# A change to a kernel

A Trainium2 kernel in raw Bass. Each change is traced through the code before it is run; then its result is given, and at the end why.

## The inputs

The reference program's inputs, by name, type and shape:

~~~text
x: float32 [384, 1024]
src: int32 [12288]
dst: int32 [12288]
edge_type_5: int32 [12288]
L0_gnn_edge_type_weights: float32 [4]
L0_gnn_wq: float32 [1024, 1024]
L0_gnn_bq: float32 [1024]
L0_gnn_wk: float32 [1024, 1024]
L0_gnn_bk: float32 [1024]
L0_gnn_wv: float32 [1024, 1024]
L0_gnn_bv: float32 [1024]
L0_gnn_wiq: float32 [1024, 1024]
L0_gnn_biq: float32 [1024]
L0_gnn_wik: float32 [1024, 1024]
L0_gnn_bik: float32 [1024]
L0_gnn_wiv: float32 [1024, 1024]
L0_gnn_biv: float32 [1024]
L0_gnn_wo: float32 [1024, 1024]
L0_gnn_bo: float32 [1024]
L0_mix_wq: float32 [1024, 1024]
L0_mix_wk: float32 [1024, 1024]
L0_mix_wv: float32 [1024, 1024]
L0_mix_wo: float32 [1024, 1024]
L0_mix_bo: float32 [1024]
L0_ffn_expert_sel: float32 [32, 1024]
L0_ffn_keys: float32 [32, 1024, 512]
L0_ffn_values: float32 [32, 512, 1024]
~~~

## The kernel

This version passes the check below. Parts that the changes do not touch are left out, as marked.

~~~python
from contextlib import ExitStack
import concourse.bass as bass
from concourse import mybir
F32 = mybir.dt.float32
FR = mybir.dt.float32r
F16 = mybir.dt.float16
BF = mybir.dt.bfloat16
I32 = mybir.dt.int32
U32 = mybir.dt.uint32
ACT = mybir.ActivationFunctionType
ALU = mybir.AluOpType
AX_X = mybir.AxisListType.X
P = 128
N = 384
NT = N // P
D = 1024
DC = D // P
H = 16
HD = D // H
E = 12288
EC = E // P
LAYERS = EC // 2
GROUPS = [0, 3, 1, 4, 2, 5]
GROUP = 16
FAR_EDGE = 1048576.0
NE = 32
ES = 512
EF = ES // P
TOPK = 4
HALF = 512
LANES = 64
SHARE = 32
WHOLE = NE // 2
FIXED = 8
LATE = NE - 4
SHARES_MAX = 44
TURNS_MAX = 1 + (SHARES_MAX + 3) // 4
SEATS = LATE + 4 * TURNS_MAX + 4
SLOTS = WHOLE + TURNS_MAX + 2
FAR = 4096.0
NOBODY = 2048.0
NEG = -1.0e30
EPS_LN = 1e-5
EPS_MIX = 1e-6
RAW = 4
SUB = 4
RING = 16
PTS = 4
PAIRS = H // 2
EARLY = 8
STEPS = PAIRS * NT
XRING = 19
BLOCK = 4
LEAD = 3
BIAS_PIECES = 4
TABLE_AT = 6
GATE_PARTS = 3
MAGIC = 0x5F3759DF - 0x40000000 - 0x400000
PROJ = [("mq", "F"), ("mk", "T"), ("mv", "T"), ("v", "F"), ("mo", "T"), ("q", "F"), ("v2", "T"),
        ("k", "F"), ("q2", "F"), ("k2", "F"), ("o", "T")]
CHUNKS = 4 * len(PROJ)
SUBS = 2 * CHUNKS
COLS = ["bq", "bk", "bv", "biq", "bik"]
CONSTS_AT = [("ident", P), ("after", P), ("ones", P), ("pair", P), ("iota", N), ("layer", EC), ("own", 2 * NT), ("first", NE)]
N_CONST = 4
N_ROWS = 3
# ... lines 67 to 71 left out
    jobs, bank, signalled, sub, at = {}, 0, 0, 0, 0
# ... lines 73 to 92 left out
def gps_layer_kernel(nc, x, edges, etw, W, cols, rows, selT, keys, values, C, xt_dram, out):
# ... lines 94 to 96 left out
    with ctx:
        def sb(name, shape, dt):
            return ctx.enter_context(nc.sbuf_tensor(name, shape, dt))
        def sem(name):
            return ctx.enter_context(nc.semaphore(name))
        arena0 = (nc.sbuf_base + 31) // 32 * 32
        arena = sb("arena", [P, 3 * 6144 + 3 * 3072 + 32 + NT * N + D + 16 * D], F32)
        def at(name, shape, dt, off):
            return nc.alloc_sbuf_tensor_at(name, shape, dt, offset=arena0 + off)
        KB = 1024
        A0, A1, A2, F0, F1, F2 = 0, 24 * KB, 48 * KB, 72 * KB, 84 * KB, 96 * KB
        MASK = 108 * KB + 128
        BIV = MASK + NT * N * 4
        RAW_AT = BIV + 4 * KB
        WHL_AT = RAW_AT + 32 * KB
# ... lines 112 to 143 left out
        at_place, before = list(range(XRING)), {}
# ... lines 145 to 150 left out
        hT = [at(f"hT{p}", [P, EF, P], F32, (A2 + 20 * KB, late_table + 2 * KB)[p]) for p in range(2)]
# ... lines 152 to 154 left out
        hsb = at("hsb", [P, ES], F32, A2 + 22 * KB)
# ... lines 156 to 158 left out
        gates = at("gates", [P, NT, NE], F32, route)
# ... lines 160 to 173 left out
        tabf = at("tabf", [P, SLOTS], F32, late_table)
# ... lines 175 to 180 left out
        m8 = at("m8", [P, NT, 8], F32, late_table + 256)
# ... lines 182 to 200 left out
        plane = [nc.dram_tensor(f"plane{k}", (N * N, 1), F32).ap() for k in range(2)]
        key_dram = nc.dram_tensor("key_dram", (E, 1), F32).ap()
        plane_rows = [p.rearrange("(t p m) o -> p t (m o)", p=P, m=N) for p in plane]
        ident, after, ones = cst["ident"], cst["after"], cst["ones"]
# ... lines 205 to 223 left out
        banks = ctx.enter_context(nc.psum_tensor("ps", [P, 8, 512], F32))
        ps = [banks[:, b, :] for b in range(8)]
# ... lines 226 to 231 left out
        s_spent = sem("s_spent")
# ... lines 233 to 304 left out
        s_g = [sem("s_g0"), sem("s_g1")]
        s_xT = sem("s_xT")
        s_xa = sem("s_xa")
        s_xd = sem("s_xd")
        s_h = sem("s_h")
        s_hT = sem("s_hT")
        s_he = sem("s_he")
        s_yh = sem("s_yh")
        s_yl = sem("s_yl")
        s_place = sem("s_place")
        s_put = sem("s_put")
        s_add = sem("s_add")
        s_out = sem("s_out")
        s_rv_a = sem("s_rv_a")
        att_units = H * NT
        def nth_split(s):
            return s + 1
        def normed_by(u):
            hp, k = u // 6, u % 6
            return "DVE" if k == 5 else "ACT" if k == 2 and hp % 2 == 0 else "POOL"
        def nth_normed(u):
            return sum(normed_by(v) == normed_by(u) for v in range(u + 1))
        def score_bank(u):
            return u % 4 if u < EARLY else (1, 0, 2, 4, 5, 3)[u % 6]
        def turn_bank(u):
            return ((0, 2, 4, 7, 5, 6) if u < 6 else (1, 0, 4, 5, 6, 3) if u < 6 * (PAIRS - 1) else (6, 3, 4, 5, 6, 3))[u % 6]
        elu_banks = []
        def head_rows(side):
            return slice(HD * side, HD * side + HD)
        def exps(act, u):
            act.wait_ge(s_m, u + 1)
            nc.scalar.activation(sm[:, u % RING, :], sm[:, u % RING, :], ACT.Exp, scale=-1.0, bias=mx[:, 1, u:u + 1],
                                 accum_out=mx[:, 2, u:u + 1]).then_inc(s_e, 1)
        def normed_act(act, u):
            act.wait_ge(s_rv_a, u // 2 + 1)
            nc.scalar.activation(sm[:, u % RING, :], sm[:, u % RING, :], ACT.Copy, scale=mx[:, 3, u:u + 1]).then_inc(s_pa, 1)
        def attention_act(act, split_out):
            def turned_even(hp, k):
                u = 6 * hp + k
                act.wait_ge(s_t, u + 1)
                if hp >= 2:
                    act.wait_ge(s_pv, hp - 1)
                nc.scalar.activation(pT[:, 2 * (hp % 2), :, k // 2 * P:(k // 2 + 1) * P],
                                     ps[turn_bank(u)][:, 0:N].rearrange("p (c n) -> p c n", n=P), ACT.Copy).then_inc(s_pt, 1)
            def pair_hi(hp):
                act.wait_ge(s_pv, hp + 1)
                nc.scalar.activation(mbh[:, hp, :], ps[7][:, 0:N], ACT.Copy).then_inc(s_oh_hi, 1)
            for u in (EARLY - 2, EARLY - 1):
                exps(act, u)
# ... lines 354 to 374 left out
        def edge_values(link):
            typ = ef[:, 2, :]
            link(nc.vector.tensor_scalar(code[:, :], typ, 0.0, w4[:, 4, 0:1], ALU.is_equal, ALU.mult))
            for k in range(1, 4):
                link(nc.vector.tensor_scalar(junk[:, 0:EC], typ, float(k), w4[:, 4, k:k + 1], ALU.is_equal, ALU.mult))
                link(nc.vector.tensor_tensor(code[:, :], code[:, :], junk[:, 0:EC], ALU.add))
        def masked(dve, u):
            dve.wait_ge(s_s, u + 1)
            if u >= RING:
                dve.wait_ge(s_t, u - RING + 1)
            nc.vector.tensor_tensor_reduce(out=sm[:, u % RING, :], in0=ps[score_bank(u)][:, 0:N], in1=mask[:, u // 2 % NT, :],
                                           scale=-float(HD) ** -0.5, scalar=3.0e38, op0=ALU.add, op1=ALU.min, accum_out=mx[:, 1, u:u + 1])\
                .then_inc(s_m, 1)
        def inverse(dve, i):
            dve.wait_ge(s_e, 2 * i + 2)
            nc.vector.reciprocal(mx[:, 3, 2 * i:2 * i + 2], mx[:, 2, 2 * i:2 * i + 2]).then_inc(s_rv_a, 1)
        def normed(dve, u):
            dve.wait_ge(s_rv_a, u // 2 + 1)
            nc.vector.tensor_scalar(sm[:, u % RING, :], sm[:, u % RING, :], mx[:, 3, u:u + 1], None, ALU.mult).then_inc(s_pd, 1)
        def attention_dve(dve, split_out):
            def turned_odd(hp, k):
                u = 6 * hp + k
                dve.wait_ge(s_t, u + 1)
                if hp >= 2:
                    dve.wait_ge(s_pv, hp - 1)
                nc.vector.tensor_copy(pT[:, 2 * (hp % 2) + 1, :, k // 2 * P:(k // 2 + 1) * P],
                                      ps[turn_bank(u)][:, 0:N].rearrange("p (c n) -> p c n", n=P)).then_inc(s_pto, 1)
            def pair_lo(hp):
                dve.wait_ge(s_oh_hi, hp + 1)
                nc.vector.tensor_tensor(mbl[:, hp, :], ps[7][:, 0:N], mbh[:, hp, :].bitcast(F32), ALU.subtract).then_inc(s_o, 1)
# ... lines 405 to 432 left out
        def attention_pool(pool):
            for i in range(STEPS):
                pool.wait_ge(s_rv_a, i + 1)
                for u in (2 * i, 2 * i + 1):
                    if normed_by(u) != "POOL":
                        continue
                    nc.gpsimd.tensor_scalar(sm[:, u % RING, :], sm[:, u % RING, :], mx[:, 3, u:u + 1], None, ALU.mult).then_inc(s_p, 1)
# ... lines 440 to 483 left out
            def turn(u):
                pe.wait_ge({"DVE": s_pd, "ACT": s_pa, "POOL": s_p}[normed_by(u)], nth_normed(u))
                bank_turned(u)
                for c in range(NT):
                    last = nc.tensor.transpose(ps[turn_bank(u)][:, c * P:(c + 1) * P], sm[:, u % RING, c * P:(c + 1) * P], ident[:, :])
                last.then_inc(s_t, 1)
            def values_of(hp):
                pe.wait_ge(s_pt, NT * hp + NT)
                pe.wait_ge(s_pto, NT * hp + NT)
                if hp >= 1:
                    pe.wait_ge(s_o, hp)
                for c in range(NT):
                    for side in range(2):
                        h = 2 * hp + side
                        last = nc.tensor.matmul(ps[7][head_rows(side), 0:N], v2[:, c, h * HD:(h + 1) * HD], pT[:, h % PTS, c, :],
                                                start=(c == 0), stop=(c == NT - 1))
                last.then_inc(s_pv, 1)
# ... lines 501 to 522 left out
        def bank_filled(eng, j, b):
            if b == j["banks"] - 1 and j["sub_end"] > j["sub"]:
                eng.wait_ge(s_used, j["sub_end"])
            else:
                eng.wait_ge(s_bank, j["signals"] + b + 1)
        def split_early(name):
            k = order.index(name)
            return k + 1 == len(order) or jobs[order[k + 1]]["kind"] is not None
        def load_done(c):
            return 16 * (c // RAW + 1)
        def ring_landed(c, j):
            return 16 * (loads_before[c] + 1) + 16 * j + (16 if at_place[c] >= XRING - 2 else 0)
        def spent(c):
            return before[c] // 2 + 1
        def keys_at(s):
            return 8 * s - 4 if s >= 2 else 8 * s
        def values_at(s):
            return 8 * s + 8 if s == 1 or 2 <= s < WHOLE - 1 else 4 if s == 0 else 8 * WHOLE - 4
        put_banks, end_banks = (6, 7, 4, 5, 6, 7), (6, 7, 0, 1, 6, 7)
        share_keys, share_values = [8 * WHOLE - 20 + n for n in (0, 1, 8, 9)], [8 * WHOLE - 8 + n for n in (0, 1, 4, 5)]
        turn_banks, part_banks, logit_banks = [(3, 7), (0, 1), (2, 3)], (4, 7, 4), (5, 7, 7)
        o1_done = jobs["o1"]["first"] + 1
        @block.sync
        def _(sp):
# ... lines 547 to 550 left out
            for c in range(CHUNKS):
# ... lines 552 to 555 left out
                if c == RAW + 1:
                    for to, n in ((bo_b, "bo"), (mbo_b, "mbo"), (biv_b, "biv")):
                        sp.dma_start(to[:, :], rows[n].to_broadcast([P, D])).then_inc(s_rows, 16)
            def expert_chunks(src_ap, first_seat, c):
                e = [sp.value_load(slotx[0:1, q:q + 1], min_val=0, max_val=NE - 1) for q in (first_seat, first_seat + 1)]
                for half in range(2):
                    for side in range(2):
                        n = c + 2 * half + side
                        sp.wait_ge(s_spent, spent(n))
                        sp.dma_start(ring[at_place[n]], src_ap[bass.ds(e[side], 1), half].rearrange("a p k n -> p (a k) n"))\
                            .then_inc(s_ring[at_place[n]], 16)
            ahead = [src_ap[2 * s + side, half] for src_ap, s in ((keys, 0), (values, 0), (keys, 1), (keys, 2), (values, 1), (keys, 3))
                     for half in range(2) for side in range(2)]
            def half_chunk(c, h):
                ks = slice(2 * h, 2 * h + 2)
                sp.dma_start(ring[at_place[c]][:, ks, :], ahead[c][:, ks, :]).then_inc(s_ring[at_place[c]], 16)
            for c, chunk in enumerate(ahead):
                if c in (0, 4):
                    sp.wait_ge(s_lo, nth_split(2 * (CHUNKS - RAW + c // 4) + 1))
# ... lines 575 to 600 left out
                elif c >= XRING:
                    sp.wait_ge(s_spent, spent(c))
                sp.dma_start(ring[at_place[c]], chunk).then_inc(s_ring[at_place[c]], 16)
            sp.wait_ge(s_slots, 1)
# ... lines 605 to 645 left out
            def rows_of_keys(k):
                g = GROUP * GROUPS[k]
                pool.dma_start(key_rows[k % 3][:, :], key_dram[g * P:(g + GROUP) * P, :].rearrange("e o -> o e").to_broadcast([P, GROUP * P]))\
                    .then_inc(s_rowk[k % 3], 16)
# ... lines 650 to 698 left out
            def pool_wait(s, value):
                pool.wait_ge(s, value)
                pool.sem_inc(s_seen, 1)
            def gather(s, p, count):
                nc.gpsimd.tensor_copy(gcol[p][:, :], gidx[:, bass.ds(s, 1)]).then_inc(s_pch, 1)
                pool_wait(s_pch, count)
                nc.gpsimd.indirect_dma_start(xg, None, xt_dram, bass.IndirectOffsetOnAxis(gcol[p][:, :].bitcast(U32), 0),
                                             bounds_check=N - 1, oob_is_err=False).then_inc(s_g[p], 16)
            def row_out(t):
                pool.wait_ge(s_xt, (1, 2, 4)[t])
                pool.dma_start(xt_dram[t * P:(t + 1) * P, :], xt[:, t, :]).then_inc(s_xtd[t], 16)
# ... lines 710 to 736 left out
        def _(act):
# ... lines 738 to 747 left out
            def link(ins):
                chain[0] += 1
                ins.then_inc(s_ach, 1)
                act.wait_ge(s_ach, chain[0])
            def split(upto):
                for s in range(done[0], min(upto, SUBS)):
                    c = s // 2
                    act.wait_ge(s_load[c % RAW], load_done(c))
                    if s >= SUB:
                        act.wait_ge(s_used, s - SUB + 1)
                    nc.scalar.activation(wh[:, s % SUB], raw[:, c % RAW, 2 * (s % 2):2 * (s % 2) + 2, :], ACT.Copy)\
                        .then_inc(s_hi, 1)
                done[0] = max(done[0], min(upto, SUBS))
            def bank_of(j, b):
                return ps[4 * j["set"] + b]
# ... lines 763 to 772 left out
            for name in order:
# ... lines 774 to 794 left out
                for b in range(j["banks"]):
# ... lines 796 to 816 left out
                    elif base in ("mq", "mk"):
# ... lines 818 to 822 left out
                        link(nc.scalar.activation(t, pb[:, 0:width], ACT.Relu, scale=-1.0))
                        nc.scalar.activation(t, t, ACT.Exp, scale=-1.0).then_inc(s_ahi, 1)
                        elu_banks.append(j["first"] + b)
            def turned_rows(t, half):
                act.wait_ge(s_xtt, 2 * t + half + 1)
                nc.scalar.activation(xtT[:, 4 * half:4 * half + 4, t * P:(t + 1) * P],
                                     ps[turn_banks[t][half]][:, :].rearrange("p (c t) -> p c t", t=P), ACT.Copy).then_inc(s_xtc, 1)
            def parts_out(t):
                act.wait_ge(s_part, t + 1)
                nc.scalar.activation(parts[t][:, :], ps[part_banks[t]][:, 0:P], ACT.Copy).then_inc(s_parted, 1)
            def gate_exp(t):
                act.wait_ge(s_r, t + 1)
                nc.scalar.activation(gates[:, t, :], ps[logit_banks[t]][:, NE * (t % 2):NE * (t % 2) + NE], ACT.Exp, scale=-1.0).then_inc(s_ra, 1)
            for half in range(2):
                turned_rows(0, half)
# ... lines 838 to 847 left out
            for half in range(2):
                act.wait_ge(s_first, half + 1)
                nc.scalar.activation(xgT[0][:, 4 * half:4 * half + 4, :], x_halves[half], ACT.Copy).then_inc(s_xa, 1)
            act.wait_ge(s_token, 1)
            act.wait_ge(s_in, 1)
            for t in range(NT):
                nc.scalar.activation(slot1h_h[:, t, :, :], inslot_h[:, t, :, :], ACT.Copy, scale=token[:, t:t + 1]).then_inc(s_1s, 1)
            def x_evict(s, p):
                act.wait_ge(s_xT, s)
                nc.scalar.activation(xgT[p][:, 0:4, :], x_halves[0], ACT.Copy).then_inc(s_xa, 1)
            def h_evict(s, gate=None, shared=False):
                if shared:
                    act.wait_ge(s_spent, 4 * s + 2)
                else:
                    act.wait_ge(s_spent, (2, 6)[s] if isinstance(s, int) and s < 2 else 4 * s)
                nc.scalar.activation(hsb[:, :], ps[0][:, :], ACT.Relu, scale=tabf[:, bass.ds(s, 1)] if gate is None else gate).then_inc(s_h, 1)
            def hT_evict(s, p):
                act.wait_ge(s_hT, s + 1)
                nc.scalar.activation(hT[p][:, :, :], ps[1][:, :].rearrange("p (c t) -> p c t", t=P), ACT.Copy).then_inc(s_he, 1)
            def y_hi(s, v, first=False, after_last=0):
                act.wait_ge(s_spent, 3 + v if first else 4 * s + 5 + v - after_last)
                if not first:
                    act.wait_ge(s_put, 6 * s - 3 + 3 * v)
                    nc.scalar.activation(yh[:, v, :], ps[4 + v], ACT.Copy).then_inc(s_yh, 1)
                else:
                    act.wait_ge(s_gate, 2)
                    nc.scalar.activation(yh[:, v, :], ps[4 + v], ACT.Copy, scale=tabf[:, 0:1]).then_inc(s_yh, 1)
            def act_slot(s, p, first=False, x_ahead=True):
                h_evict(s + 1)
                if x_ahead and not first:
                    x_evict(s + 2, p)
                hT_evict(s + 1, 1 - p)
                if x_ahead and first:
                    x_evict(s + 2, p)
                for v in range(2):
                    y_hi(s, v)
            h_evict(0, 1.0)
            hT_evict(0, 0)
            act.wait_ge(s_slots, 1)
            y_hi(0, 0, first=True)
            act.wait_ge(s_gate, 1)
            y_hi(0, 1, first=True)
            x_evict(1, 1)
            act.wait_ge(s_gate, 2)
            h_evict(1)
            x_evict(2, 0)
            hT_evict(1, 1)
            act_slot(1, 1, first=True)
            with act.Fori(1, WHOLE // 2 - 1) as j:
                for p in range(2):
                    act_slot(2 * j + p, p)
            act_slot(WHOLE - 2, 0)
            for v in range(2):
                y_hi(WHOLE - 1, v, after_last=2)
# ... lines 902 to 910 left out
        def _(dve):
            chain = [0]
            def link(ins):
                chain[0] += 1
                ins.then_inc(s_dch, 1)
                dve.wait_ge(s_dch, chain[0])
            done = [0]
            units = [0]
            def same_keys(u):
                k, c = u // 4, u % 4
                if c == 0:
                    dve.wait_ge(s_rowk[k % 3], 16 * (k // 3 + 1))
                for q in range(4 * c, 4 * c + 4):
                    g = GROUP * GROUPS[k] + q
                    link(nc.vector.scalar_tensor_tensor(junk[:, :], key_rows[k % 3][:, q * P:(q + 1) * P], ef[:, 3, g:g + 1],
                                                        after[:, :], ALU.is_equal, ALU.mult, accum_out=dup[:, g:g + 1]))
                if c == 3:
                    gs = slice(GROUP * GROUPS[k], GROUP * GROUPS[k] + GROUP)
                    nc.vector.scalar_tensor_tensor(idx[:, gs], dup[:, gs], FAR_EDGE, ef[:, 3, gs], ALU.mult, ALU.add).then_inc(s_idx, 1)
            def split(upto):
                for s in range(done[0], min(upto, SUBS)):
                    dve.wait_ge(s_hi, nth_split(s))
                    nc.vector.tensor_tensor(wl[:, s % SUB], raw[:, (s // 2) % RAW, 2 * (s % 2):2 * (s % 2) + 2, :],
                                            wh[:, s % SUB].bitcast(F32), ALU.subtract).then_inc(s_lo, 1)
                    if s >= jobs["mq1"]["sub_end"]:
                        for u in range(units[0], min(units[0] + (2 if s == jobs["mv0"]["sub_end"] else 1), 4 * len(GROUPS))):
                            same_keys(u)
                            units[0] += 1
                done[0] = max(done[0], min(upto, SUBS))
            def row_stats(t, k):
                link(nc.vector.bn_stats(stats[:, t, k, :], acc[:, t, k * 512:(k + 1) * 512]))
            def norms(t0, t1, out_tile, done_sem, parts):
                for t in range(t0, t1):
                    link(nc.vector.bn_aggr(mv2[:, t, 0:2], stats[:, t, :, :].rearrange("p a b -> p (a b)")))
# ... lines 945 to 976 left out
            def first_lo(kb, done_sem):
                dve.wait_ge(s_hi, nth_split(0))
                nc.vector.tensor_tensor(wl[:, 0, kb], raw[:, 0, kb, :], wh[:, 0, kb].bitcast(F32), ALU.subtract).then_inc(done_sem, 1)
# ... lines 980 to 1108 left out
            def step(ins):
                rv[0] += 1
                ins.then_inc(s_rv, 1)
            def steps_done():
                dve.wait_ge(s_rv, rv[0])
            def rlink(ins):
                step(ins)
                steps_done()
            iota = cst["iota"]
            def four(a, inner):
                return a.to_broadcast([P, NT, TOPK, inner])
            def sigmoid(t0, t1):
                dve.wait_ge(s_ra, t1 + 1)
                rlink(nc.vector.tensor_scalar(gates[:, t0:t1, :], gates[:, t0:t1, :], 1.0, None, ALU.add))
                rlink(nc.vector.reciprocal(gates[:, t0:t1, :], gates[:, t0:t1, :]))
                for t in range(t0, t1):
                    step(nc.vector.max(m8[:, t, :], gates[:, t, :]))
                steps_done()
            def choose(t0, t1):
                for t in range(t0, t1):
                    step(nc.vector.max_index(i8[:, t, :], m8[:, t, :], gates[:, t, :]))
                steps_done()
                rlink(nc.vector.tensor_copy(i8f[:, t0:t1, :], i8[:, t0:t1, :]))
                rlink(nc.vector.tensor_tensor(oh[:, t0:t1, :, :], iota[:, None, None, 0:NE].to_broadcast([P, t1 - t0, TOPK, NE]),
                                              i8f[:, t0:t1, 0:TOPK, None].to_broadcast([P, t1 - t0, TOPK, NE]), ALU.is_equal))
                nc.vector.tensor_reduce(member[:, t0:t1, :], oh[:, t0:t1, :, :].rearrange("p t k e -> p t e k"), AX_X, ALU.max).then_inc(s_mem, t1 - t0)
            def lanes_of_pair0(t0, t1, made):
                dve.wait_ge(s_rank01, made)
                rlink(nc.vector.scalar_tensor_tensor(rank01[:, t0:t1, :], member[:, t0:t1, 0:2], -float(LANES),
                                                     ps[1][:, 2 * t0:2 * t1].rearrange("p (t h) -> p t h", h=2), ALU.mult, ALU.add))
                nc.vector.tensor_tensor(pair0[:, t0:t1, :].rearrange("p t (h r) -> p t h r", r=LANES),
                                        lane_less[:, None, None, :].to_broadcast([P, t1 - t0, 2, LANES]),
                                        rank01[:, t0:t1, :, None].to_broadcast([P, t1 - t0, 2, LANES]), ALU.is_equal).then_inc(s_pair0, 1)
            sigmoid(0, 2)
            choose(0, 2)
# ... lines 1144 to 1154 left out
            def tiles(row):
                return row[:, None, :].to_broadcast([P, NT, NE])
# ... lines 1157 to 1201 left out
            nc.vector.tensor_tensor(inslot_h[:, :, :, :], four(iota_h[:, None, None, 0:SLOTS], SLOTS), four(slot_h[:, :, :, None], SLOTS),
                                    ALU.is_equal).then_inc(s_in, 1)
            for t in range(NT):
                ks = slice(t * TOPK, (t + 1) * TOPK)
                nc.vector.tensor_tensor(lane1h_h[:, ks, :], rank_of_lane[:, None, :].to_broadcast([P, TOPK, P]),
                                        pos_h[:, 0, ks, None].to_broadcast([P, TOPK, P]), ALU.is_equal).then_inc(s_1h, 1)
            dve.wait_ge(s_r, NT + 3)
            nc.vector.tensor_scalar(gidx[:, :], ps[5][:, 0:SLOTS], -1.0, NOBODY, ALU.mult, ALU.add).then_inc(s_tab, 1)
            nc.vector.tensor_scalar(tokf[:, :], ps[5][:, 0:SLOTS], -1.0, NOBODY, ALU.mult, ALU.add).then_inc(s_tab, 1)
            lane = cst["own"][:, 0:1]
            nc.vector.scalar_tensor_tensor(seat_hit[:, 0, :], seat, lane, iota[:, 0:NE], ALU.is_equal, ALU.mult,
                                           accum_out=expert_of[:, 0:1]).then_inc(s_seat, 1)
            nc.vector.scalar_tensor_tensor(seat_hit[:, 1, :], mores, turn_of_lane[:, 0:1], ones[:, 0:NE], ALU.is_le, ALU.mult,
                                           accum_out=expert_of[:, 1:2]).then_inc(s_seat, 1)
            top = m8[:, :, 0:TOPK]
            rest = [gate_rest[:, k, :].rearrange("p (t k) -> p t k", k=TOPK) for k in range(2)]
            part = [gate_bf[:, :, k].rearrange("p (t k) -> p t k", k=TOPK) for k in range(GATE_PARTS)]
            rlink(nc.vector.tensor_copy(part[0], top))
            rlink(nc.vector.tensor_tensor(rest[0], top, part[0], ALU.subtract))
            rlink(nc.vector.tensor_copy(part[1], rest[0]))
            rlink(nc.vector.tensor_tensor(rest[1], rest[0], part[1], ALU.subtract))
            rlink(nc.vector.tensor_copy(part[2], rest[1]))
            rlink(nc.vector.tensor_scalar(slots[:, :], mores[:, NE - 1:NE], 7.0, None, ALU.add))
            dve.wait_ge(s_seats, 1)
            rlink(nc.vector.tensor_scalar(slotx[:, :], ps[7][:, 0:SEATS], float(NE - 1), None, ALU.min))
            nc.vector.tensor_single_scalar(slots[:, :], slots[:, :], 2, ALU.logical_shift_right).then_inc(s_slots, 1)
            dve.wait_ge(s_tab, 2)
            nc.vector.tensor_tensor(gate_parts[:, :, :, :],
                                    inslot_h.rearrange("p t k s -> p (t k) s")[:, :, None, :].to_broadcast([P, NT * TOPK, GATE_PARTS, SLOTS]),
                                    gate_bf[:, :, :, None].to_broadcast([P, NT * TOPK, GATE_PARTS, SLOTS]), ALU.mult).then_inc(s_gate, 1)
            dve.wait_ge(s_slots, 1)
            def x_evict(s, p):
                dve.wait_ge(s_xT, s)
                nc.vector.tensor_copy(xgT[p][:, 4:8, :], x_halves[1]).then_inc(s_xd, 1)
            def place_of(s, p):
                nc.vector.tensor_scalar(place[p][:, :], iota[:, :], tokf[:, bass.ds(s, 1)], None, ALU.is_equal).then_inc(s_place, 1)
            def y_lo(s, v):
                dve.wait_ge(s_yh, 2 * s + v + 1)
                if isinstance(s, int) and s == 0:
                    nc.vector.scalar_tensor_tensor(yl[:, v, :], ps[4 + v], tabf[:, 0:1], yh[:, v, :].bitcast(F32), ALU.mult, ALU.subtract)\
                        .then_inc(s_yl, 1)
                else:
                    nc.vector.tensor_tensor(yl[:, v, :], ps[4 + v], yh[:, v, :].bitcast(F32), ALU.subtract).then_inc(s_yl, 1)
            def y_add(s, g, bank):
                dve.wait_ge(s_put, 6 * s + g + 1)
                rows_of = acc[:, g % NT, g // NT * HALF:(g // NT + 1) * HALF]
                nc.vector.tensor_tensor(rows_of, ps[bank], rows_of, ALU.add).then_inc(s_add, 1)
            def dve_slot(s, p, x_ahead=True, adds=True):
                if adds:
                    for g in range(6):
                        y_add(s - 1, g, put_banks[g])
                if x_ahead:
                    x_evict(s + 2, p)
                place_of(s, p)
                for v in range(2):
                    y_lo(s, v)
            dve.wait_ge(s_r, NT + 4)
# ... lines 1259 to 1261 left out
            y_lo(0, 0)
            y_lo(0, 1)
            x_evict(1, 1)
            for g in range(6):
                y_add(0, g, put_banks[g])
            x_evict(2, 0)
            dve_slot(1, 1, adds=False)
            with dve.Fori(1, WHOLE // 2 - 1) as j:
                for p in range(2):
                    dve_slot(2 * j + p, p)
            dve_slot(WHOLE - 2, 0)
            dve_slot(WHOLE - 1, 0, x_ahead=False)
            turns = dve.value_load(slots[0:1, 0:1], min_val=1, max_val=TURNS_MAX)
# ... lines 1275 to 1284 left out
        def _(pe):
            def mm3(o, ah, al, bh_, bl_, start, stop):
                nc.tensor.matmul(o, ah, bh_, start=start, stop=False)
                nc.tensor.matmul(o, ah, bl_, start=False, stop=False)
                return nc.tensor.matmul(o, al, bh_, start=False, stop=stop)
            def keep_turning(count):
                for _ in range(count):
                    nc.tensor.transpose(ps[7][:, 0:P], ident, ident)
            def keep_warm(count):
                for _ in range(count):
                    nc.tensor.matmul(ps[0][:, :], ones_h, after_h[:, None, :].to_broadcast([P, 4, P]), start=True, stop=True)
# ... lines 1296 to 1319 left out
            def mix_tile(t):
                j = jobs[f"mix{t}"]
                if t == 0:
                    pe.wait_ge(s_free, end["lin"])
                else:
                    pe.wait_ge(s_free, end[f"mix{t - 1}"])
                for c in range(DC):
                    to = ps[4 * j["set"] + c // 3]
                    last = nc.tensor.matmul(to[:, (c % 3) * (P + 2):(c % 3 + 1) * (P + 2)], mq[:, c, t * P:(t + 1) * P],
                                            kvks[:, c, :], start=True, stop=True)
                    if c % 3 == 2 or c == DC - 1:
                        last.then_inc(s_bank, 1)
# ... lines 1332 to 1341 left out
                    def turn_x(t, o):
                        return nc.tensor.transpose(ps[o][:, t * P:(t + 1) * P], xn[:, t, o * P:(o + 1) * P], ident)
# ... lines 1344 to 1447 left out
            def turn_rows(t, half):
                for b in range(4):
                    last = nc.tensor.transpose(ps[turn_banks[t][half]][:, b * P:(b + 1) * P], xt[:, t, (4 * half + b) * P:(4 * half + b + 1) * P],
                                               ident[:, :])
                last.then_inc(s_xtt, 1)
            def logit_parts(t):
                for c in range(0, DC, 4):
                    pe.wait_ge(s_xtc, 2 * t + c // 4 + 1)
                    for q in range(4):
                        last = nc.tensor.matmul(ps[part_banks[t]][NE * q:NE * q + NE, 0:P], sel[:, c + q, :], xtT[:, c + q, t * P:(t + 1) * P],
                                                start=(c == 0), stop=(c == DC - 4))
                last.then_inc(s_part, 1)
            def logits(t):
                pe.wait_ge(s_parted, t + 1)
                pe.wait_ge(s_stack, 1)
                col0 = NE * (t % 2)
                nc.tensor.matmul(ps[logit_banks[t]][:, col0:col0 + NE], parts[t][:, :], stack[:, :], start=True, stop=True).then_inc(s_r, 1)
            pe.wait_ge(s_free, o1_done)
            for t in range(2):
# ... lines 1467 to 1476 left out
            pe.wait_ge(s_xt, NT)
            turn_rows(2, 0)
            pe.wait_ge(s_xt, NT + 1)
            turn_rows(2, 1)
            keep_warm(1)
            logit_parts(2)
            keep_warm(4)
            pe.wait_ge(s_mem, 2)
            nc.tensor.matmul(ps[1][:, 0:2], after_h, member[:, 0, 0:2], start=True, stop=True)
            nc.tensor.matmul(ps[1][:, 2:4], ones_h, member[:, 0, 0:2], start=True, stop=False)
            nc.tensor.matmul(ps[1][:, 2:4], after_h, member[:, 1, 0:2], start=False, stop=True).then_inc(s_rank01, 1)
            logits(2)
            zero_h = small[:, 2, :].bitcast(F16)
            pe.wait_ge(s_zero, 1)
            for half in range(2):
                nc.tensor.matmul(x_halves[half][:, :, :], ones_h, zero_h[:, None, :].to_broadcast([P, 8, HD]), start=True, stop=False)
            keep_warm(1)
            def tokens_of_pair0(t):
                for c in range(DC):
                    last = nc.tensor.matmul(x_halves[c // 4][:, c % 4, :], xt[:, t, c * P:(c + 1) * P], pair0[:, t, :],
                                            start=False, stop=(t == NT - 1 and c % 4 == 3))
                    if t == NT - 1 and c % 4 == 3:
                        last.then_inc(s_first, 1)
                if t < 2:
                    last.then_inc(s_rows01, 1)
# ... lines 1502 to 1518 left out
            def token_table():
                for q in range(NT * TOPK):
                    if q % TOPK == 0:
                        pe.wait_ge(s_1s, q // TOPK + 1)
                        pe.wait_ge(s_1h, q // TOPK + 1)
                    last = nc.tensor.matmul(ps[5][:, 0:SLOTS], lane1h_h[:, q, :], slot1h_h[:, q // TOPK, q % TOPK, :],
                                            start=(q == 0), stop=(q == NT * TOPK - 1))
                last.then_inc(s_r, 1)
            def seats_row():
                pe.wait_ge(s_seat, 2)
                for k in range(2):
                    last = nc.tensor.matmul(ps[7][:, 0:SEATS], expert_of[:, k:k + 1].to_broadcast([P, P]), ident[:, 0:SEATS],
                                            start=(k == 0), stop=(k == 1))
                last.then_inc(s_seats, 1)
            def gate_table():
                pe.wait_ge(s_gate, 1)
                for q in range(NT * TOPK):
                    last = nc.tensor.matmul(ps[6][:, 0:GATE_PARTS * SLOTS], lane1h_h[:, q, :], gate_parts[:, q, :, :].rearrange("p r s -> p (r s)"),
                                            start=(q == 0), stop=(q == NT * TOPK - 1))
                last.then_inc(s_r, 1)
            def two_experts(c, to, what, k, kc, first, fin):
                for side in range(2):
                    half = slice(LANES * side, LANES * side + LANES)
                    if kc == 0:
                        pe.wait_ge(s_ring[at_place[c + side]], ring_landed(c + side, 0))
                    last = nc.tensor.matmul(to[half, :], what[:, k, half], ring[at_place[c + side]][:, kc, :], start=first, stop=fin)
                if kc == 3:
                    last.then_inc(s_spent, 1)
            def shared(places, to, what, half, i, first, fin):
                for k in range(4):
                    for q in range(4):
                        n = places[q] + 2 * half
                        lanes = slice(SHARE * q, SHARE * q + SHARE)
                        if k == 0:
                            pe.wait_ge(s_ring[at_place[n]], ring_landed(n, i))
                        last = nc.tensor.matmul(to[lanes, :], what[:, k, lanes], ring[at_place[n]][:, k, :],
                                                start=(first and k == 0), stop=(fin and k == 3))
                last.then_inc(s_spent, 1)
            def shared_slot(i):
                s = i + WHOLE
                pe.wait_ge(s_xa, s + 2)
                pe.wait_ge(s_h, s)
                shared(share_keys, ps[0], xgT[0][:, 0:4], 0, i, True, False)
                pe.wait_ge(s_xd, s)
# ... lines 1563 to 1565 left out
                x_T(s + 1, 1, 16 * i + 16 * (WHOLE // 2) + 16)
                pe.wait_ge(s_he, s + 1)
                for v in range(2):
                    pe.wait_ge(s_add, 6 * s - 3 + v)
                    shared(share_values, ps[4 + v], hT[0], v, i, True, True)
            def put(s, g, p, bank):
                v, t = g // NT, g % NT
                if g == 0:
                    pe.wait_ge(s_place, s + 1)
                if t == 0:
                    pe.wait_ge(s_yl, 2 * s + v + 1)
                to = place[p][:, t * P:(t + 1) * P]
                nc.tensor.matmul(ps[bank], to, yh[:, v, :], start=True, stop=False)
                nc.tensor.matmul(ps[bank], to, yl[:, v, :], start=False, stop=True).then_inc(s_put, 1)
            def put_block(s, p, where=put_banks, groups=range(6)):
                for g in groups:
                    if g in (0, 1) and (not isinstance(s, int) or s >= 1):
                        pe.wait_ge(s_add, 6 * s - 1 + g)
                    if g >= 4:
                        pe.wait_ge(s_add, 6 * s - 3 + g)
                    put(s, g, p, where[g])
            def do_keys(s, p):
                if isinstance(s, int) and s == 0:
                    pe.wait_ge(s_xa, 1)
                else:
                    pe.wait_ge(s_xa, s + 2)
                    pe.wait_ge(s_h, s)
                for k in range(DC):
                    if k == DC // 2:
                        if isinstance(s, int) and s == 0:
                            pe.wait_ge(s_xa, 2)
                        else:
                            pe.wait_ge(s_xd, s)
                    if k == TABLE_AT and isinstance(s, int) and s == 0:
                        token_table()
                    two_experts(keys_at(s) + 2 * (k // 4), ps[0], xgT[p], k, k % 4, k == 0, k == DC - 1)
            def do_values(s, p, v):
                if v == 0:
                    pe.wait_ge(s_he, s + 1)
                if v == 1 and isinstance(s, int) and s == 0:
                    pe.wait_ge(s_tab, 2)
                if not isinstance(s, int) or s >= 1:
                    pe.wait_ge(s_add, 6 * s - 3 + v)
                for k in range(EF):
                    two_experts(values_at(s) + 2 * v, ps[4 + v], hT[p], k, k, k == 0, k == EF - 1)
            def x_T(s, p, landed):
                pe.wait_ge(s_g[p], landed)
                pe.wait_ge(s_xa, s + 1)
                if not isinstance(s, int) or s >= 2:
                    pe.wait_ge(s_xd, s - 1)
                for b in range(DC):
                    last = nc.tensor.transpose(ps[2 + b // 4][:, (b % 4) * P:(b % 4 + 1) * P], xg[:, b * P:(b + 1) * P], ident[:, :])
                last.then_inc(s_xT, 1)
            def h_T(s):
                pe.wait_ge(s_h, s + 1)
                if not isinstance(s, int) or s >= 1:
                    pe.wait_ge(s_he, s)
                for b in range(EF):
                    last = nc.tensor.transpose(ps[1][:, b * P:(b + 1) * P], hsb[:, b * P:(b + 1) * P], ident[:, :])
                last.then_inc(s_hT, 1)
            def pe_slot(s, p):
                do_keys(s + 1, 1 - p)
                if s == 1:
                    do_values(s, p, 0)
                    h_T(s + 1)
                else:
                    put_block(s - 1, 1 - p)
                x_T(s + 2, p, 16 * ((s + 3) // 2))
                if s >= 2:
                    h_T(s + 1)
                    do_values(s, p, 0)
                do_values(s, p, 1)
            do_keys(0, 0)
            seats_row()
            h_T(0)
            do_values(0, 0, 0)
            gate_table()
            do_values(0, 0, 1)
            x_T(1, 1, 16)
            pe.wait_ge(s_gate, 2)
            put_block(0, 0, groups=range(3))
            do_keys(1, 1)
            put_block(0, 0, groups=range(3, 6))
            x_T(2, 0, 16)
            h_T(1)
            for s in range(1, WHOLE - 1):
                pe_slot(s, s % 2)
            put_block(WHOLE - 2, 0)
            for v in range(2):
                do_values(WHOLE - 1, 1, v)
            pe.wait_ge(s_slots, 1)
            turns = pe.value_load(slots[0:1, 0:1], min_val=1, max_val=TURNS_MAX)
# ... lines 1658 to 1660 left out
def kernel(**inputs):
# ... lines 1662 to 1667 left out
    def given(name, a):
        a = _np.ascontiguousarray(a)
        arrays["in_" + name] = a
        return nc.dram_tensor("in_" + name, a.shape, _mybir.dt.from_np(a.dtype), kind="ExternalInput").ap()
    a = {k: _np.asarray(v) for k, v in inputs.items()}
    def edge_layout(v):
        return v.reshape(EC, P).T
    def weight_layout(w):
        return w.T.reshape(2, 4, P, 2, HALF).transpose(3, 0, 2, 1, 4).reshape(4, P, 4, HALF)
# ... lines 1677 to 1679 left out
    W = {n: given("w_" + n, weight_layout(a[names[n]])) for n, _ in PROJ}
    cols = given("cols", _np.stack([a[gnn + n].reshape(DC, P).T for n in COLS], axis=1))
    rows = {n: given("row_" + n, a[k].reshape(1, D)) for n, k in (("bo", gnn + "bo"), ("mbo", mix + "bo"), ("biv", gnn + "biv"))}
    selT = given("sel", a[ffn + "expert_sel"].reshape(NE, DC, P).transpose(2, 1, 0))
    keys = given("keys", a[ffn + "keys"].reshape(NE, 2, 4, P, ES).transpose(0, 1, 3, 2, 4))
    values = given("values", a[ffn + "values"].reshape(NE, EF, P, 2, HALF).transpose(0, 3, 2, 1, 4))
# ... lines 1686 to 1688 left out
    consts = {
        "ident": _np.eye(P), "after": p[None, :] > p[:, None], "ones": _np.ones((P, P)),
        "pair": (p[None, :] // HD) == (p[:, None] // HD), "iota": _np.tile(_np.arange(N), (P, 1)),
        "layer": _np.tile(4 * (_np.arange(EC) % LAYERS) + 32, (P, 1)), "own": _np.concatenate([tok, FAR - tok], axis=1),
        "first": _np.tile(P * _np.arange(NE), (P, 1)),
    }
    C = {"all": given("c_all", _np.concatenate([_np.asarray(consts[n]).astype(f4) for n, _ in CONSTS_AT], axis=1))}
    C["iotah"] = given("c_iotah", consts["iota"].astype(_np.float16))
    xt_dram = nc.dram_tensor("xt_dram", (N, D), F32).ap()
    out = nc.dram_tensor("out_dram", (N, D), F32, kind="ExternalOutput").ap()
# ... lines 1699 to 1704 left out
~~~

## The check

Each version is built for the chip and then run in the instruction-level simulator with its race detector on. The run must end, and the outputs must be finite and agree with the reference within bounds. A version can fail by a data race, a semaphore race, a deadlock, NaN or inf, wrong values, a read of memory that it has not written, or a refusal by the build. The simulator fills memory that was never written with NaN and refuses most reads of bytes that still belong to an earlier tile.

## Change 1, to the kernel above

~~~diff
--- before.py
+++ after.py
@@ -308,6 +308,8 @@
         s_xd = sem("s_xd")
         s_h = sem("s_h")
         s_hT = sem("s_hT")
+        s_h_right = sem("s_h_right")
+        s_he_right = sem("s_he_right")
         s_he = sem("s_he")
         s_yh = sem("s_yh")
         s_yl = sem("s_yl")
@@ -535,9 +537,11 @@
         def spent(c):
             return before[c] // 2 + 1
         def keys_at(s):
-            return 8 * s - 4 if s >= 2 else 8 * s
+            return 8 * s - 4 if s >= 3 else (0, 8, 14)[s]
         def values_at(s):
-            return 8 * s + 8 if s == 1 or 2 <= s < WHOLE - 1 else 4 if s == 0 else 8 * WHOLE - 4
+            return 8 * s + 8 if 2 <= s < WHOLE - 1 else 4 if s == 0 else 8 * WHOLE - 4
+        def values_chunk(s, v):
+            return (12, 18)[v] if s == 1 else values_at(s) + 2 * v
         put_banks, end_banks = (6, 7, 4, 5, 6, 7), (6, 7, 0, 1, 6, 7)
         share_keys, share_values = [8 * WHOLE - 20 + n for n in (0, 1, 8, 9)], [8 * WHOLE - 8 + n for n in (0, 1, 4, 5)]
         turn_banks, part_banks, logit_banks = [(3, 7), (0, 1), (2, 3)], (4, 7, 4), (5, 7, 7)
@@ -564,8 +568,9 @@
                         sp.wait_ge(s_spent, spent(n))
                         sp.dma_start(ring[at_place[n]], src_ap[bass.ds(e[side], 1), half].rearrange("a p k n -> p (a k) n"))\
                             .then_inc(s_ring[at_place[n]], 16)
-            ahead = [src_ap[2 * s + side, half] for src_ap, s in ((keys, 0), (values, 0), (keys, 1), (keys, 2), (values, 1), (keys, 3))
-                     for half in range(2) for side in range(2)]
+            in_order = [(keys, 0, 0), (keys, 0, 1), (values, 0, 0), (values, 0, 1), (keys, 1, 0), (keys, 1, 1),
+                        (values, 1, 0), (keys, 2, 0), (keys, 2, 1), (values, 1, 1), (keys, 3, 0), (keys, 3, 1)]
+            ahead = [src_ap[2 * s + side, half] for src_ap, s, half in in_order for side in range(2)]
             def half_chunk(c, h):
                 ks = slice(2 * h, 2 * h + 2)
                 sp.dma_start(ring[at_place[c]][:, ks, :], ahead[c][:, ks, :]).then_inc(s_ring[at_place[c]], 16)
@@ -859,26 +864,27 @@
                 if shared:
                     act.wait_ge(s_spent, 4 * s + 2)
                 else:
-                    act.wait_ge(s_spent, (2, 6)[s] if isinstance(s, int) and s < 2 else 4 * s)
-                nc.scalar.activation(hsb[:, :], ps[0][:, :], ACT.Relu, scale=tabf[:, bass.ds(s, 1)] if gate is None else gate).then_inc(s_h, 1)
+                    act.wait_ge(s_spent, (2, 6, 9)[s] if isinstance(s, int) and s < 3 else 4 * s)
+                cols = slice(0, ES if gate is None else ES // 2)
+                nc.scalar.activation(hsb[:, cols], ps[0][:, cols], ACT.Relu, scale=tabf[:, bass.ds(s, 1)] if gate is None else gate).then_inc(s_h, 1)
             def hT_evict(s, p):
                 act.wait_ge(s_hT, s + 1)
+                if isinstance(s, int) and s == 0:
+                    nc.scalar.activation(hT[p][:, 0:2, :], ps[1][:, 0:2 * P].rearrange("p (c t) -> p c t", t=P), ACT.Copy).then_inc(s_he, 1)
+                    return
                 nc.scalar.activation(hT[p][:, :, :], ps[1][:, :].rearrange("p (c t) -> p c t", t=P), ACT.Copy).then_inc(s_he, 1)
             def y_hi(s, v, first=False, after_last=0):
-                act.wait_ge(s_spent, 3 + v if first else 4 * s + 5 + v - after_last)
+                act.wait_ge(s_spent, 3 + v if first else (7, 10)[v] if isinstance(s, int) and s == 1 else 4 * s + 5 + v - after_last)
                 if not first:
                     act.wait_ge(s_put, 6 * s - 3 + 3 * v)
                     nc.scalar.activation(yh[:, v, :], ps[4 + v], ACT.Copy).then_inc(s_yh, 1)
                 else:
                     act.wait_ge(s_gate, 2)
                     nc.scalar.activation(yh[:, v, :], ps[4 + v], ACT.Copy, scale=tabf[:, 0:1]).then_inc(s_yh, 1)
-            def act_slot(s, p, first=False, x_ahead=True):
+            def act_slot(s, p):
                 h_evict(s + 1)
-                if x_ahead and not first:
-                    x_evict(s + 2, p)
+                x_evict(s + 2, p)
                 hT_evict(s + 1, 1 - p)
-                if x_ahead and first:
-                    x_evict(s + 2, p)
                 for v in range(2):
                     y_hi(s, v)
             h_evict(0, 1.0)
@@ -890,9 +896,13 @@
             x_evict(1, 1)
             act.wait_ge(s_gate, 2)
             h_evict(1)
+            hT_evict(1, 1)
             x_evict(2, 0)
-            hT_evict(1, 1)
-            act_slot(1, 1, first=True)
+            y_hi(1, 0)
+            h_evict(2)
+            x_evict(3, 1)
+            hT_evict(2, 0)
+            y_hi(1, 1)
             with act.Fori(1, WHOLE // 2 - 1) as j:
                 for p in range(2):
                     act_slot(2 * j + p, p)
@@ -1119,8 +1129,7 @@
                 return a.to_broadcast([P, NT, TOPK, inner])
             def sigmoid(t0, t1):
                 dve.wait_ge(s_ra, t1 + 1)
-                rlink(nc.vector.tensor_scalar(gates[:, t0:t1, :], gates[:, t0:t1, :], 1.0, None, ALU.add))
-                rlink(nc.vector.reciprocal(gates[:, t0:t1, :], gates[:, t0:t1, :]))
+                rlink(nc.vector.tensor_scalar(gates[:, t0:t1, :], gates[:, t0:t1, :], -1.0, -1.0, ALU.mult, ALU.add))
                 for t in range(t0, t1):
                     step(nc.vector.max(m8[:, t, :], gates[:, t, :]))
                 steps_done()
@@ -1205,6 +1214,9 @@
                 ks = slice(t * TOPK, (t + 1) * TOPK)
                 nc.vector.tensor_tensor(lane1h_h[:, ks, :], rank_of_lane[:, None, :].to_broadcast([P, TOPK, P]),
                                         pos_h[:, 0, ks, None].to_broadcast([P, TOPK, P]), ALU.is_equal).then_inc(s_1h, 1)
+            top = m8[:, :, 0:TOPK]
+            rlink(nc.vector.reciprocal(top, top))
+            rlink(nc.vector.tensor_scalar(top, top, -1.0, None, ALU.mult))
             dve.wait_ge(s_r, NT + 3)
             nc.vector.tensor_scalar(gidx[:, :], ps[5][:, 0:SLOTS], -1.0, NOBODY, ALU.mult, ALU.add).then_inc(s_tab, 1)
             nc.vector.tensor_scalar(tokf[:, :], ps[5][:, 0:SLOTS], -1.0, NOBODY, ALU.mult, ALU.add).then_inc(s_tab, 1)
@@ -1213,7 +1225,6 @@
                                            accum_out=expert_of[:, 0:1]).then_inc(s_seat, 1)
             nc.vector.scalar_tensor_tensor(seat_hit[:, 1, :], mores, turn_of_lane[:, 0:1], ones[:, 0:NE], ALU.is_le, ALU.mult,
                                            accum_out=expert_of[:, 1:2]).then_inc(s_seat, 1)
-            top = m8[:, :, 0:TOPK]
             rest = [gate_rest[:, k, :].rearrange("p (t k) -> p t k", k=TOPK) for k in range(2)]
             part = [gate_bf[:, :, k].rearrange("p (t k) -> p t k", k=TOPK) for k in range(GATE_PARTS)]
             rlink(nc.vector.tensor_copy(part[0], top))
@@ -1222,9 +1233,13 @@
             rlink(nc.vector.tensor_tensor(rest[1], rest[0], part[1], ALU.subtract))
             rlink(nc.vector.tensor_copy(part[2], rest[1]))
             rlink(nc.vector.tensor_scalar(slots[:, :], mores[:, NE - 1:NE], 7.0, None, ALU.add))
+            dve.wait_ge(s_spent, 2)
+            nc.vector.tensor_scalar(hsb[:, ES // 2:], ps[0][:, ES // 2:], 0.0, None, ALU.max).then_inc(s_h_right, 1)
             dve.wait_ge(s_seats, 1)
             rlink(nc.vector.tensor_scalar(slotx[:, :], ps[7][:, 0:SEATS], float(NE - 1), None, ALU.min))
             nc.vector.tensor_single_scalar(slots[:, :], slots[:, :], 2, ALU.logical_shift_right).then_inc(s_slots, 1)
+            dve.wait_ge(s_hT, 1)
+            nc.vector.tensor_copy(hT[0][:, 2:4, :], ps[1][:, 2 * P:].rearrange("p (c t) -> p c t", t=P)).then_inc(s_he_right, 1)
             dve.wait_ge(s_tab, 2)
             nc.vector.tensor_tensor(gate_parts[:, :, :, :],
                                     inslot_h.rearrange("p t k s -> p (t k) s")[:, :, None, :].to_broadcast([P, NT * TOPK, GATE_PARTS, SLOTS]),
@@ -1246,10 +1261,9 @@
                 dve.wait_ge(s_put, 6 * s + g + 1)
                 rows_of = acc[:, g % NT, g // NT * HALF:(g // NT + 1) * HALF]
                 nc.vector.tensor_tensor(rows_of, ps[bank], rows_of, ALU.add).then_inc(s_add, 1)
-            def dve_slot(s, p, x_ahead=True, adds=True):
-                if adds:
-                    for g in range(6):
-                        y_add(s - 1, g, put_banks[g])
+            def dve_slot(s, p, x_ahead=True):
+                for g in range(6):
+                    y_add(s - 1, g, put_banks[g])
                 if x_ahead:
                     x_evict(s + 2, p)
                 place_of(s, p)
@@ -1265,7 +1279,10 @@
             for g in range(6):
                 y_add(0, g, put_banks[g])
             x_evict(2, 0)
-            dve_slot(1, 1, adds=False)
+            place_of(1, 1)
+            y_lo(1, 0)
+            x_evict(3, 1)
+            y_lo(1, 1)
             with dve.Fori(1, WHOLE // 2 - 1) as j:
                 for p in range(2):
                     dve_slot(2 * j + p, p)
@@ -1480,12 +1497,13 @@
             turn_rows(2, 1)
             keep_warm(1)
             logit_parts(2)
-            keep_warm(4)
+            keep_warm(2)
+            logits(2)
+            keep_warm(1)
             pe.wait_ge(s_mem, 2)
             nc.tensor.matmul(ps[1][:, 0:2], after_h, member[:, 0, 0:2], start=True, stop=True)
             nc.tensor.matmul(ps[1][:, 2:4], ones_h, member[:, 0, 0:2], start=True, stop=False)
             nc.tensor.matmul(ps[1][:, 2:4], after_h, member[:, 1, 0:2], start=False, stop=True).then_inc(s_rank01, 1)
-            logits(2)
             zero_h = small[:, 2, :].bitcast(F16)
             pe.wait_ge(s_zero, 1)
             for half in range(2):
@@ -1607,7 +1625,9 @@
                 if not isinstance(s, int) or s >= 1:
                     pe.wait_ge(s_add, 6 * s - 3 + v)
                 for k in range(EF):
-                    two_experts(values_at(s) + 2 * v, ps[4 + v], hT[p], k, k, k == 0, k == EF - 1)
+                    if k == EF // 2 and v == 0 and isinstance(s, int) and s == 0:
+                        pe.wait_ge(s_he_right, 1)
+                    two_experts(values_chunk(s, v), ps[4 + v], hT[p], k, k, k == 0, k == EF - 1)
             def x_T(s, p, landed):
                 pe.wait_ge(s_g[p], landed)
                 pe.wait_ge(s_xa, s + 1)
@@ -1618,23 +1638,20 @@
                 last.then_inc(s_xT, 1)
             def h_T(s):
                 pe.wait_ge(s_h, s + 1)
-                if not isinstance(s, int) or s >= 1:
+                if isinstance(s, int) and s == 0:
+                    pe.wait_ge(s_h_right, 1)
+                else:
                     pe.wait_ge(s_he, s)
                 for b in range(EF):
                     last = nc.tensor.transpose(ps[1][:, b * P:(b + 1) * P], hsb[:, b * P:(b + 1) * P], ident[:, :])
                 last.then_inc(s_hT, 1)
             def pe_slot(s, p):
                 do_keys(s + 1, 1 - p)
-                if s == 1:
-                    do_values(s, p, 0)
-                    h_T(s + 1)
-                else:
-                    put_block(s - 1, 1 - p)
+                put_block(s - 1, 1 - p)
                 x_T(s + 2, p, 16 * ((s + 3) // 2))
-                if s >= 2:
-                    h_T(s + 1)
-                    do_values(s, p, 0)
-                do_values(s, p, 1)
+                h_T(s + 1)
+                for v in range(2):
+                    do_values(s, p, v)
             do_keys(0, 0)
             seats_row()
             h_T(0)
@@ -1646,9 +1663,14 @@
             put_block(0, 0, groups=range(3))
             do_keys(1, 1)
             put_block(0, 0, groups=range(3, 6))
+            h_T(1)
             x_T(2, 0, 16)
-            h_T(1)
-            for s in range(1, WHOLE - 1):
+            do_values(1, 1, 0)
+            do_keys(2, 0)
+            x_T(3, 1, 32)
+            h_T(2)
+            do_values(1, 1, 1)
+            for s in range(2, WHOLE - 1):
                 pe_slot(s, s % 2)
             put_block(WHOLE - 2, 0)
             for v in range(2):
~~~

### Trace

1. Hunks, in order.
 - Two semaphores, `s_h_right` and `s_he_right`.
 - `keys_at`, new `values_chunk`, `in_order`: ring indices 12-19 reordered.
 - `h_evict`: count 9 for s=2; the gated call (slot 0) takes columns 0:256 of `ps[0]`. `hT_evict(0)` takes columns 0:256 of `ps[1]`. `y_hi(1,v)` waits 7 and 10.
 - ACT's slot-1 sequence unrolled.
 - `sigmoid` keeps -(1+e); `top` is inverted and negated later in `m8`.
 - DVE takes the right halves of `ps[0]` and `ps[1]` for slot 0.
 - DVE's slot 1 unrolled.
 - `logits(2)` moved before the `s_mem` wait (bank 7).
 - PE: `do_values(0,0,0)` waits `s_he_right` at k=2, `h_T(0)` waits `s_h_right`, slot 1 is unrolled.

2. Do the ring indices agree? `in_order` with two sides gives keys0 0-3, values0 4-7, keys1 8-11, values1 half 0 at 12-13, keys2 14-17, values1 half 1 at 18-19, keys3 20-23. `keys_at` gives 0, 8, 14, then 8*3-4=20. `values_chunk(1,v)` gives 12, 18, and `values_at(2)` is 24. PE consumes them in index order, so `spent(c) = before[c] // 2 + 1` still matches. Part of the loading code (lines 575-600) is left out. The printed lines show no mismatch.

3. Do the `s_spent` counts agree? `do_keys(0)` gives 1,2; values0 3,4; `do_keys(1)` 5,6; `do_values(1,1,0)` 7; `do_keys(2,0)` 8,9; `do_values(1,1,1)` 10. ACT waits 2, 6, 9 for h and 7, 10 for `y_hi(1,v)`. Slot 2: `do_keys(3)` gives 11,12 and `h_evict(3)` waits 12; its values give 13,14, as `4*s+5+v` asks. In a middle trip, s=8, h(9) waits 36 and the values are 37,38. At s=14, h(15) waits 60 and the values are 61,62. Closed.

4. Could the unrolled slot 1 deadlock or overwrite?
 - PE `h_T(1)` needs `s_h`=2 and `s_he`=1. ACT then does `hT_evict(1,1)` and `x_evict(2,0)`, matching PE's `h_T(1)`, `x_T(2)`.
 - `x_T(2)` waits `s_xa`>=3 (two first halves plus `x_evict(1)`) and `s_xd`>=1.
 - `do_values(1,1,0)` waits `s_he`>=2 and `s_add`>=3, which frees bank 4, the bank of put 2.
 - `do_keys(2,0)` waits `s_xa`>=4, `s_h`>=2, `s_xd`>=2. `x_T(3,1,32)` waits `s_xa`>=4, `s_xd`>=2; its gather count equals the old `16*((1+3)//2)`.
 - ACT's `y_hi(1,0)`, `h_evict(2)`, `x_evict(3,1)`, `hT_evict(2,0)`, `y_hi(1,1)` each need only earlier PE work. DVE's `y_lo(1,0)` needs `s_yh`=3, then `x_evict(3,1)` needs `s_xT`=3, in the same order.
 - `put_block(1,1)` writes bank 4 after `s_yl`=3 and bank 5 after `s_yl`=4. `hsb` is rewritten for slot 2 only after ACT has waited for `s_hT`=2.
 No cycle and no overwrite.

5. Is `place_of(1,1)` too early? It now precedes `x_evict(3,1)`. `place[1]` has no earlier put reader: slot 0 uses `place[0]`. Its address is left out, so aliasing is not judged.

6. Are the gates right? e+1 becomes -1*e-1, so the largest negative is the largest sigmoid. `max_index` runs on the same stored values. Later `rlink(nc.vector.reciprocal(top, top))` and a multiply by -1 give 1/(1+e), each linked, before `part[0]` reads. Operands are SBUF fp32, legal on VectorE. Hidden readers of `gates` are not shown. The printed consumers close this.

7. `logits(2)` writes `ps[7][:, 0:32]`, while `gate_exp(1)` reads columns 32:64 of bank 7. The old order put `s_mem`=2 between them. Now only `s_parted`=3 can. If ACT's hidden lines 838-847 place `gate_exp(1)` before `parts_out(2)`, ACT's strict FIFO and that completion semaphore order them. The deciding lines are left out; no fault is claimed. `s_r` still counts logits 0, 1, 2 in order.

8. Slot 0's split: does each half have its guards? DVE writes `hsb` 256:512 after `s_spent`=2, and `h_T(0)` waits `s_h`=1 and `s_h_right`=1. `hT[0][:, 2:4]` is written after `s_hT`=1, and PE waits `s_he_right` before k=2. The next write of `ps[0]`, `do_keys(1)`, and of `ps[1]`, `h_T(1)`, follow those PE waits. ACT's later full write of `hsb` is ordered through `s_hT`. The bytes are guarded.

9. Does the extra DVE work stall? DVE waits `s_spent`=2. PE reaches it through `token_table()`, whose `s_1h` and `s_1s` are supplied earlier. `s_seat`=2 was signalled before, so `seats_row` proceeds. `h_T(0)` then signals `s_hT`, and `gate_table` comes after `do_values(0,0,0)`, whose right half DVE has supplied first. No cycle.

10. Are the two readers of one bank ordered? ACT: `act.wait_ge(s_spent, (2, 6, 9)[s] ...)`, then a read of `ps[0][:, 0:256]`. DVE: `dve.wait_ge(s_spent, 2)`, then `nc.vector.tensor_scalar(hsb[:, ES // 2:], ps[0][:, ES // 2:], ...)`. Both are released by the same PE increment. Each fp32 bank is 2048 bytes, so both halves lie in bank 0, on all four quadrants. ACT signals `s_h` and DVE `s_h_right`; neither waits for the other, only PE waits for both. The PSUM page of the Trainium skill says that two engines on one bank and quadrant collide, ScalarE read with VectorE read included, at disjoint columns too, with wrong data and an error.

11. The same happens on bank 1: ACT's `hT_evict(0,0)` waits `s_hT`=1 and reads columns 0:256, while DVE waits `s_hT`=1 and reads 256:512. Elsewhere readers stay apart: `x_evict` gives ACT bank 2 and DVE bank 3, and `y_lo` waits `s_yh` before it rereads ACT's bank. The split drops that separation in two places.

12. Weighing. Counts, ring indices, gate values and waits close on the printed lines. The unordered ACT and DVE accesses to bank 0, then bank 1, remain, and bank 0 is met first. Both engines become eligible at the same instant unless DVE is late. Whether the detector counts read against read on disjoint columns is the uncertainty; by byte overlap alone it would be clean. Bank 7 is second, possible only under a hidden order. The forecast is a PSUM bank conflict at slot 0's `ps[0]` evacuation.

Verdict before the run: it fails with a data race (chance of passing: 47 in 100).

### Result

The version failed with a data race.

~~~text
PsumBankConflict: PSUM bank conflict (core 0): DVE READ(ps) and the earlier Activation READ(ps) both use PSUM bank 0, partitions 0-31, and nothing orders them: the earlier instruction is Activation instruction #288 and engine DVE is only synchronized with Activation instructions through #287.
Prior Instruction I-2831 : ACT Activation wait:S[s_spent]>=2 out=[dt.float32@hsb_100_set:[[512, 128], [1, 256]]] in=[dt.float32@ps_set:[[4096, 128], [1, 256]], 0, 1, 0] func=ActivationFunctionType.Relu  update:S[s_h]++1
Current Instruction I-4261 : DVE TensorScalarPtr wait:S[s_spent]>=2 out=[dt.float32@hsb_100_set+256:[[512, 128], [1, 256]]] in=[dt.float32@ps_set+256:[[4096, 128], [1, 256]], 0] op0=AluOpType.max reverse0=False op1=AluOpType.bypass reverse1=False apply_transpose=False is_tensor_scalar_addr=False is_scalar_tensor_tensor=False is_tensor_tensor_scan=False negate_second_output=False  update:S[s_h_right]++1
~~~

## Trying a fix

Steps 10 and 11 already found this. The message shows Activation I-2831 on columns 0:256 and DVE I-4261 from +256, both released by `s_spent`>=2, on bank 0; DVE knows Activation only through #287, one short of #288. Bank 0 needs an order, and bank 1 its own separation.

~~~diff
--- before.py
+++ after.py
@@ -1235,4 +1235,5 @@
             rlink(nc.vector.tensor_scalar(slots[:, :], mores[:, NE - 1:NE], 7.0, None, ALU.add))
             dve.wait_ge(s_spent, 2)
+            dve.wait_ge(s_h, 1)
             nc.vector.tensor_scalar(hsb[:, ES // 2:], ps[0][:, ES // 2:], 0.0, None, ALU.max).then_inc(s_h_right, 1)
             dve.wait_ge(s_seats, 1)
@@ -1240,5 +1241,5 @@
             nc.vector.tensor_single_scalar(slots[:, :], slots[:, :], 2, ALU.logical_shift_right).then_inc(s_slots, 1)
             dve.wait_ge(s_hT, 1)
-            nc.vector.tensor_copy(hT[0][:, 2:4, :], ps[1][:, 2 * P:].rearrange("p (c t) -> p c t", t=P)).then_inc(s_he_right, 1)
+            nc.vector.tensor_copy(hT[0][:, 2:4, :], ps[0][:, 2 * P:].rearrange("p (c t) -> p c t", t=P)).then_inc(s_he_right, 1)
             dve.wait_ge(s_tab, 2)
             nc.vector.tensor_tensor(gate_parts[:, :, :, :],
@@ -1644,5 +1645,6 @@
                     pe.wait_ge(s_he, s)
                 for b in range(EF):
-                    last = nc.tensor.transpose(ps[1][:, b * P:(b + 1) * P], hsb[:, b * P:(b + 1) * P], ident[:, :])
+                    to = ps[0] if isinstance(s, int) and s == 0 and b >= EF // 2 else ps[1]
+                    last = nc.tensor.transpose(to[:, b * P:(b + 1) * P], hsb[:, b * P:(b + 1) * P], ident[:, :])
                 last.then_inc(s_hT, 1)
             def pe_slot(s, p):
~~~

DVE now reads bank 0 after ACT's `s_h`=1, which needs nothing from DVE's later work. `h_T(0)` waits for both reads before its right transposes reuse bank 0, so ACT reads bank 1 while DVE reads bank 0. `do_keys(1, 1)` overwrites bank 0 only after `s_he_right`. No count changes. The risk is a later fault in the unrolled slot 1, or in left-out loading and address lines; the printed waits close, so a pass is likelier. Chance of passing: 81 in 100.

The patched version passed the check.

The pass bears out the patch's two repairs, for bank 0 and bank 1, together in the simulator; neither was tested alone, and the patched version was not run on a chip. The patch cures the fault: `dve.wait_ge(s_h, 1)` orders the bank 0 reads, and the right transposes in bank 0 keep ACT and DVE on different banks for `hT[0]`. It gives up the overlap of the two ReLU halves; the work stays split. The printed lines show no further place to mend.

## Why change 1 failed

The rule that decides is that two engines using one PSUM bank in the same 32-partition quadrant must be ordered, reads included and at disjoint columns too. It comes from the check's message and the PSUM page of the Trainium skill. Before the change ACT alone read `ps[0]` and `ps[1]` for slot 0, so no second reader needed an order.

A chip would be harmed whenever the reads overlap in time, which the shared release allows and no wait prevents. How often they would overlap is not shown, since DVE has its linked gate operations to finish before its read.

The trace in hindsight. The forecast before the first run was right, and step 10 decided it. The result settles step 12's doubt: the checker counts two reads at disjoint columns of one bank.

Step 7 is false in "Now only `s_parted`=3 can": before `logits(2)`, `logit_parts(2)` also waits for ACT through `s_xtc`, at 2*2+0+1 = 5 and then 6. Whether `gate_exp(1)` comes before either signal rests on left-out lines. The patched version keeps the moved `logits(2)` and passes in the simulator.

Steps 2 and 5 also leaned on left-out lines, and step 6 closed although readers of `gates` may be hidden. No message names step 11's bank 1 pair, and no run tested it alone. The patched version separates that pair by bank.

To carry over. When a PSUM evacuation is split between ScalarE and VectorE, check that a wait orders the two accesses if they fall in the same bank and quadrant; disjoint columns, or both being reads, do not make them safe.
